# A change to a kernel

A Trainium2 kernel in Tile for eight cores. Each change is traced through the code before it is run; then its result is given, and at the end why.

## The inputs

From the reference program:

~~~python
kernel_name = 'mk_decoder_preln_d1_seqx_r4_6a5b68'
~~~

The reference program's inputs, by name, type and shape, before any split over the cores:

~~~text
x: bfloat16 [16, 256, 512]
ctx_2048: bfloat16 [16, 256, 512]
L0_attn_wq: bfloat16 [1024, 512]
L0_attn_wk: bfloat16 [256, 512]
L0_attn_wv: bfloat16 [128, 512]
L0_attn_wo: bfloat16 [512, 512]
L0_attn_lambda_q1: bfloat16 [16]
L0_attn_lambda_k1: bfloat16 [16]
L0_attn_lambda_q2: bfloat16 [16]
L0_attn_lambda_k2: bfloat16 [16]
L0_ffn_gate_w: bfloat16 [8, 512]
L0_ffn_w_gate: bfloat16 [8, 512, 352]
L0_ffn_w_up: bfloat16 [8, 512, 352]
L0_ffn_w_down: bfloat16 [8, 352, 512]
L0_ffn_sw_gate: bfloat16 [512, 1408]
L0_ffn_sw_up: bfloat16 [512, 1408]
L0_ffn_sw_down: bfloat16 [1408, 512]
L0_ffn_shared_gate_w: bfloat16 [512, 1]
~~~

## The kernel

This version passes the check below.

~~~python
import math
import numpy as np
import concourse.bass as bass
import concourse.tile as tile
from concourse import mybir
from concourse.libnrt import ArmIdentity, get_dma_mask_from_physical
F16 = mybir.dt.float16
F32 = mybir.dt.float32
BF = mybir.dt.bfloat16
ACT = mybir.ActivationFunctionType
ALU = mybir.AluOpType
U32 = mybir.dt.uint32
I32 = mybir.dt.int32
AX = mybir.AxisListType
BOUND = 60.0 * 60.0
LAMBDA_INIT = 0.8 - 0.6 * math.exp(-0.3 * 12)
def input_shard_spec():
    all8 = ("core_a", "core_b", "hbm")
    return {"x": (all8, None, None), "ctx_2048": (all8, None, None)}
def _tables():
    inv = 1.0 / 10000.0 ** (np.arange(0, 16, 2, dtype=np.float32) / 16)
    fr = np.arange(256, dtype=np.float32)[:, None] * inv[None]
    cos, sin = np.cos(fr), np.sin(fr)
    ck = np.concatenate([cos, cos], -1)
    sk = np.concatenate([-sin, sin], -1)
    tab = np.concatenate([ck * 0.25, sk * 0.25, ck, sk], -1).astype(np.float32).reshape(2, 128, 64)
    km = np.zeros((32, 128))
    qm = np.zeros((32, 128))
    for b in range(32):
        for t in range(4):
            km[b, 4 * b + t] = -(2.0 ** (-20 + 36 * t))
            qm[b, 4 * b + t] = 2.0 ** (-36 * t)
        qm[b, : 4 * b] = 2.0**36
    return np.concatenate(
        [np.eye(128), tab[0], tab[1], np.tile(km, (4, 1)), np.tile(qm, (4, 1))], -1
    ).astype(np.float32)
def _mix(*streams):
    live = [[g, n, 0] for g, n in streams]
    while live:
        s = min(live, key=lambda v: (v[2] + 1) / v[1])
        try:
            next(s[0])
            s[2] += 1
            yield
        except StopIteration:
            live.remove(s)
def _chain(*gens):
    for g in gens:
        yield from g
_PA = {}
def _core(node, logical):
    if not _PA:
        for k in range(512):
            a = ArmIdentity(k, n=512)
            _PA[a.node_id_4, a.logical] = a.pa
    return _PA[node, logical]
def kernel(tc, ins, outs):
    nc = tc.nc
    x_d, ctx_d = ins["x"], ins["ctx_2048"]
    const = nc.inline_tensor(_tables(), name="consts")
    CAP = 128
    NEXP = 8
    x1d = nc.dram_tensor("x1d", [4, 128, 512], F32)
    xgd = [nc.dram_tensor(f"xgd{b}", [NEXP * CAP + 128, 512], F16) for b in range(2)]
    ygd = [nc.dram_tensor(f"ygd{b}", [NEXP * CAP + 128, 512], BF) for b in range(2)]
    with tc.tile_pool(name="w", bufs=1) as wp, tc.tile_pool(name="s", bufs=1) as sp, tc.tile_pool(
        name="e", bufs=3
    ) as ep, tc.tile_pool(name="t", bufs=2) as tp, tc.tile_pool(name="q", bufs=4) as qp, tc.tile_pool(
        name="r3", bufs=3
    ) as rp3, tc.tile_pool(name="p2", bufs=6) as pp2, tc.tile_pool(
        name="ps", bufs=3, space=bass.MemoryType.PSUM
    ) as psS, tc.tile_pool(name="pm", bufs=2, space=bass.MemoryType.PSUM) as psM:
        x_sb = [sp.tile([128, 512], BF, name=f"x_sb{t}", tag=f"xy{t}") for t in range(4)]
        xv = x_d[:, :, :].rearrange("b (t p) f -> p (b t) f", p=128)
        for t in range(2):
            nc.sync.dma_start(out=x_sb[t][:], in_=xv[:, t, :])
        cst = tp.tile([128, 384], F32, name="cst", tag="pt")
        rope_t = wp.tile([128, 128], F32, name="rope_t")
        nc.sync.dma_start(out=cst[:, 0:128], in_=const[:, 0:128])
        nc.sync.dma_start(out=rope_t[:], in_=const[:, 128:256])
        nc.sync.dma_start(out=cst[:, 128:384], in_=const[:, 256:512])
        wnat = sp.tile([128, 15, 512], BF, name="wnat", tag="big")
        nc.sync.dma_start(out=wnat[:, 8:10], in_=ins["L0_attn_wk"][:, :].rearrange("(t p) f -> p t f", p=128))
        nc.sync.dma_start(out=wnat[:, 10:11], in_=ins["L0_attn_wv"][:, :].rearrange("(t p) f -> p t f", p=128))
        nc.sync.dma_start(out=wnat[:, 0:4], in_=ins["L0_attn_wq"][0:512, :].rearrange("(t p) f -> p t f", p=128))
        nc.sync.dma_start(out=wnat[:, 4:8], in_=ins["L0_attn_wq"][512:1024, :].rearrange("(t p) f -> p t f", p=128))
        for t in range(2, 4):
            nc.sync.dma_start(out=x_sb[t][:], in_=xv[:, t, :])
        nc.sync.dma_start(out=wnat[:, 11:15], in_=ins["L0_attn_wo"][:, :].rearrange("(t p) f -> p t f", p=128))
        ctx_sb = wp.tile([128, 4, 512], BF, name="ctx_sb")
        nc.sync.dma_start(out=ctx_sb[:], in_=ctx_d[:, :, :].rearrange("b (t p) f -> p (b t) f", p=128))
        lam = wp.tile([128, 4, 16], BF, name="lam")
        for i, n in enumerate(["q1", "k1", "q2", "k2"]):
            nc.sync.dma_start(out=lam[:, i, :], in_=ins["L0_attn_lambda_" + n][:].partition_broadcast(128))
        gw = wp.tile([8, 512], BF, name="gw")
        nc.sync.dma_start(out=gw[:], in_=ins["L0_ffn_gate_w"][:, :])
        gT = wp.tile([128, 4, 9], BF, name="gT")
        nc.sync.dma_start(out=gT[:, :, 8:9], in_=ins["L0_ffn_shared_gate_w"][:, :].rearrange("(k p) o -> p k o", p=128))
        s_g = wp.tile([128, 4, 1408], BF, name="s_g")
        s_u = wp.tile([128, 4, 1408], BF, name="s_u")
        s_d = wp.tile([128, 11, 512], BF, name="s_d")
        nc.sync.dma_start(out=s_g[:], in_=ins["L0_ffn_sw_gate"][:, :].rearrange("(k p) f -> p k f", p=128))
        nc.sync.dma_start(out=s_u[:], in_=ins["L0_ffn_sw_up"][:, :].rearrange("(k p) f -> p k f", p=128))
        nc.sync.dma_start(out=s_d[:], in_=ins["L0_ffn_sw_down"][:, :].rearrange("(k p) f -> p k f", p=128))
        zt = wp.tile([128, 512], F16, name="zt")
        nc.gpsimd.memset(zt[:], 0.0)
        for b in range(2):
            nc.sync.dma_start(
                out=xgd[b][:, :].rearrange("(a p) f -> p a f", p=128), in_=zt[:].unsqueeze(1).to_broadcast([128, NEXP + 1, 512])
            )
            nc.sync.dma_start(out=ygd[b][NEXP * CAP : NEXP * CAP + 128, :], in_=zt[:].bitcast(BF))
        def load_expert(e):
            wgu = ep.tile([128, 2, 4, 384], BF, name="wgu")
            wdn = ep.tile([128, 3, 512], BF, name="wdn")
            nc.gpsimd.memset(wgu[:, :, :, 352:384], 0.0)
            nc.sync.dma_start(out=wgu[:, 0, :, 0:352], in_=ins["L0_ffn_w_gate"][e, :, :].rearrange("(k p) f -> p k f", p=128))
            nc.sync.dma_start(out=wgu[:, 1, :, 0:352], in_=ins["L0_ffn_w_up"][e, :, :].rearrange("(k p) f -> p k f", p=128))
            nc.sync.dma_start(out=wdn[:, 0:2], in_=ins["L0_ffn_w_down"][e, 0:256, :].rearrange("(k p) f -> p k f", p=128))
            nc.sync.dma_start(out=wdn[0:96, 2], in_=ins["L0_ffn_w_down"][e, 256:352, :])
            return wgu, wdn
        idb = wp.tile([128, 128], BF, name="idb")
        idh = wp.tile([128, 128], F16, name="idh")
        km = wp.tile([128, 4, 128], BF, name="km")
        qm = wp.tile([128, 2, 128], BF, name="qm")
        nc.vector.tensor_copy(idb[:], cst[:, 0:128])
        nc.vector.tensor_copy(idh[:], cst[:, 0:128])
        nc.vector.tensor_copy(km[:], cst[:, 128:256].unsqueeze(1).to_broadcast([128, 4, 128]))
        nc.vector.tensor_copy(qm[:], cst[:, 256:384].unsqueeze(1).to_broadcast([128, 2, 128]))
        mhalf = wp.tile([128, 1], F32, name="mhalf")
        nc.vector.memset(mhalf[:], -0.5)
        onesf = wp.tile([128, 1], F32, name="onesf")
        nc.vector.memset(onesf[:], 1.0)
        onesb = wp.tile([128, 128], F16, name="onesb")
        nc.gpsimd.memset(onesb[:], 1.0)
        before = wp.tile([128, 128], F16, name="before")
        nc.gpsimd.affine_select(
            out=before[:], in_=onesb[:], pattern=[[1, 128]], compare_op=ALU.is_gt, fill=0.0, base=0, channel_multiplier=-1
        )
        iota8 = wp.tile([128, 8], F32, name="iota8")
        base8 = wp.tile([128, 8], F32, name="base8")
        nc.gpsimd.iota(iota8[:], pattern=[[1, 8]], base=0, channel_multiplier=0, allow_small_or_imprecise_dtypes=True)
        nc.gpsimd.iota(base8[:], pattern=[[CAP, 8]], base=0, channel_multiplier=0, allow_small_or_imprecise_dtypes=True)
        hsel = wp.tile([128, 4], BF, name="hsel")
        nc.gpsimd.memset(hsel[:], 0.0)
        for j in range(4):
            nc.gpsimd.memset(hsel[32 * j : 32 * j + 32, j : j + 1], 1.0)
        flag = wp.tile([128, 8], F32, name="flag")
        nc.vector.memset(flag[:], 0.0)
        kmax = wp.tile([4, 4], F32, name="kmax")
        lp = wp.tile([128, 2, 16], F32, name="lp")
        l12 = wp.tile([128, 2], F32, name="l12")
        nlam = wp.tile([128, 1], F32, name="nlam")
        def lambdas():
            nc.vector.tensor_tensor(lp[:], lam[:, 0:4:2, :], lam[:, 1:4:2, :], op=ALU.mult)
            nc.vector.tensor_reduce(l12[:], lp[:], axis=AX.X, op=ALU.add)
            nc.scalar.activation(l12[:], l12[:], ACT.Exp)
            nc.vector.tensor_tensor(nlam[:], l12[:, 1:2], l12[:, 0:1], op=ALU.subtract)
            nc.vector.tensor_scalar(nlam[:], nlam[:], -LAMBDA_INIT, 1.0 - LAMBDA_INIT, op0=ALU.add, op1=ALU.mult)
        def layernorm(dst, src, scale=1.0):
            st = tp.tile([128, 6], F32, name="st")
            mv = tp.tile([128, 2], F32, name="mv")
            rs = tp.tile([128, 1], F32, name="rs")
            nc.vector.bn_stats(st[:], src)
            nc.vector.bn_aggr(mv[:], st[:])
            nc.gpsimd.tensor_scalar(rs[:], mv[:, 1:2], 1e-5, None, op0=ALU.add)
            nc.gpsimd.tensor_tensor(rs[:], rs[:], mhalf[:], op=ALU.pow)
            if scale != 1.0:
                nc.gpsimd.tensor_scalar(rs[:], rs[:], scale, None, op0=ALU.mult)
            nc.vector.tensor_scalar(dst, src, mv[:, 0:1], rs[:], op0=ALU.subtract, op1=ALU.mult)
        def transpose_tok(dstT, src, tt):
            p = psM.tile([128, 4, 128], F16, name="pm")
            for k in range(4):
                nc.tensor.transpose(p[:, k, :], src[:, k * 128 : (k + 1) * 128], idh[:])
            nc.scalar.copy(dstT[:, :, tt * 128 : (tt + 1) * 128], p[:])
        wT = wp.tile([128, 4, 1408], BF, name="wT")
        woT = wp.tile([128, 4, 512], BF, name="woT")
        def tr_w(dst, t0, n, col0):
            for k in range(4):
                p = psM.tile([128, 512], BF, name="pm")
                for j in range(n):
                    nc.tensor.transpose(p[:, j * 128 : (j + 1) * 128], wnat[:, t0 + j, k * 128 : (k + 1) * 128], idb[:])
                o = dst[:, k, col0 : col0 + n * 128]
                if k % 2:
                    nc.scalar.copy(o, p[:, : n * 128])
                else:
                    nc.vector.tensor_copy(o, p[:, : n * 128])
        x1 = [sp.tile([128, 512], F32, name=f"x1_{t}") for t in range(4)]
        class Attention:
            def __init__(self, b):
                self.b = b
                self.qT = {}
            def cs(self, qt, i):
                return rope_t[:, qt * 64 + i * 16 : qt * 64 + i * 16 + 16]
            def rope(self, ps, nh, c, s):
                t1 = rp3.tile([128, nh, 16], F16, name="rt1", tag="rt")
                t2 = rp3.tile([128, nh, 2, 8], F16, name="rt2", tag="rt")
                pv = ps.rearrange("p (h d) -> p h d", d=16)
                pr = ps.rearrange("p (h a d) -> p h a d", a=2, d=8)
                nc.vector.tensor_tensor(t1[:], pv, c.unsqueeze(1).to_broadcast([128, nh, 16]), op=ALU.mult)
                for a in range(2):
                    nc.vector.tensor_tensor(
                        t2[:, :, a, :], pr[:, :, 1 - a, :],
                        s[:, a * 8 : a * 8 + 8].unsqueeze(1).to_broadcast([128, nh, 8]), op=ALU.mult,
                    )
                return t1, t2[:].rearrange("p h a d -> p h (a d)")
            def q_proj(self, i):
                qpad = self.qpad[i] = sp.tile([128, 2, 8, 4, 32], F16, name=f"qpad{i}")
                nc.gpsimd.memset(qpad[:], 0.0)
                for qt in range(2):
                    ps = psM.tile([128, 512], F32, name="pm")
                    for k in range(4):
                        nc.tensor.matmul(ps[:], self.xnT[:, k, qt * 128 : qt * 128 + 128], wT[:, k, i * 512 : i * 512 + 512], start=k == 0, stop=k == 3)
                    t1, t2 = self.rope(ps[:], 32, self.cs(qt, 0), self.cs(qt, 1))
                    for kvb in range(2):
                        o = qpad[:, qt, kvb * 4 : kvb * 4 + 4, :, 0:16].rearrange("p r j d -> p j r d")
                        a1 = t1[:, kvb * 16 : kvb * 16 + 16, :].rearrange("p (j r) d -> p j r d", r=4)
                        a2 = t2[:, kvb * 16 : kvb * 16 + 16, :].rearrange("p (j r) d -> p j r d", r=4)
                        nc.gpsimd.tensor_tensor(o, a1, a2, op=ALU.add)
                    yield
            def prologue(self):
                b = self.b
                self.xnT = rp3.tile([128, 4, 256], F16, name="xnT", tag="xT")
                self.qpad = {}
                kpad = sp.tile([128, 2, 4, 4, 32], F16, name="kpad")
                self.kT = tp.tile([128, 4, 256], F16, name="kT")
                self.vaug = tp.tile([128, 2, 8, 17], F16, name="vaug")
                nc.gpsimd.memset(kpad[:], 0.0)
                nc.gpsimd.memset(kpad[:, :, :, :, 16:17], 1.0)
                nc.gpsimd.memset(self.vaug[:, :, :, 16:17], 1.0)
                for qt in range(2):
                    xn = tp.tile([128, 512], F16, name="xn")
                    layernorm(xn[:], x_sb[b * 2 + qt][:])
                    transpose_tok(self.xnT, xn, qt)
                    yield
                if b == 0:
                    tr_w(wT, 8, 3, 1024)
                    tr_w(wT, 0, 4, 0)
                    tr_w(wT, 4, 4, 512)
                for qt in range(2):
                    ps = psM.tile([128, 512], F32, name="pm")
                    for k in range(4):
                        nc.tensor.matmul(ps[:, 0:384], self.xnT[:, k, qt * 128 : qt * 128 + 128], wT[:, k, 1024:1408], start=k == 0, stop=k == 3)
                    t1, t2 = self.rope(ps[:, 0:256], 16, self.cs(qt, 2), self.cs(qt, 3))
                    nc.gpsimd.tensor_tensor(
                        kpad[:, qt, :, :, 0:16].rearrange("p a j d -> p (a j) d"), t1[:], t2, op=ALU.add
                    )
                    nc.scalar.copy(self.vaug[:, qt, :, 0:16], ps[:, 256:384].rearrange("p (h d) -> p h d", d=16))
                    yield
                for qt in range(2):
                    p = psM.tile([128, 4, 128], F16, name="pm")
                    for a in range(4):
                        nc.tensor.transpose(p[:, a, :], kpad[:, qt, a].rearrange("p j d -> p (j d)"), idh[:])
                    nc.scalar.copy(self.kT[:, :, qt * 128 : qt * 128 + 128], p[:])
                    yield
                yield from self.q_proj(0)
            def q_transpose(self, s0):
                i, kvb = s0
                if s0 not in self.qT:
                    self.qT[s0] = qp.tile([128, 4, 256], F16, name="qT")
                for qt in range(2):
                    p = psM.tile([128, 4, 128], F16, name="pm")
                    for g in range(4):
                        nc.tensor.transpose(p[:, g, :], self.qpad[i][:, qt, kvb * 4 + g].rearrange("p j d -> p (j d)"), idh[:])
                    nc.scalar.copy(self.qT[s0][:, :, qt * 128 : qt * 128 + 128], p[:])
                    yield
            def pass1(self, s0):
                i, kvb = s0
                kb = i * 2 + kvb
                yield from self.q_transpose(s0)
                qT = self.qT[s0]
                for qt in range(2):
                    nk = 128 * (qt + 1)
                    gpb = 512 // nk
                    for g0 in range(0, 4, gpb):
                        for jp in range(2):
                            ps = psS.tile([128, 2, gpb, nk], F32, name="pss")
                            for j2 in range(2):
                                j = jp * 2 + j2
                                nc.tensor.matmul(
                                    ps[:, j2, :, nk - 128 : nk], qm[32 * j : 32 * j + 32, 0, :], km[32 * j : 32 * j + 32, 0:gpb, :],
                                    start=True, stop=False, tile_position=(32 * j, 0), skip_group_check=True,
                                )
                            for gg in range(gpb):
                                for j2 in range(2):
                                    j = jp * 2 + j2
                                    nc.tensor.matmul(
                                        ps[:, j2, gg, :], qT[32 * j : 32 * j + 32, g0 + gg, qt * 128 : qt * 128 + 128],
                                        self.kT[32 * j : 32 * j + 32, kb, 0:nk],
                                        start=False, stop=True, tile_position=(32 * j, 0), skip_group_check=True,
                                    )
                            nc.vector.tensor_reduce(
                                self.qpad[i][:, qt, kvb * 4 + g0 : kvb * 4 + g0 + gpb, jp * 2 : jp * 2 + 2, 16:17].rearrange("p g j o -> p j (g o)"),
                                ps[:], axis=AX.X, op=ALU.max, negate=True,
                            )
                            yield
                yield from self.q_transpose(s0)
            def pass2(self, s0):
                i, kvb = s0
                kb = i * 2 + kvb
                on = self.on_t[kvb]
                qT = self.qT[s0]
                for rp in range(2):
                    pts = []
                    for r2 in range(2):
                        rr = rp * 2 + r2
                        pt = tp.tile([128, 4, 384], F16, name="pt")
                        pts.append(pt)
                        for jp in range(2):
                            ps = psS.tile([128, 2, 512], F32, name="pss")
                            for j2 in range(2):
                                j = jp * 2 + j2
                                nc.tensor.matmul(
                                    ps[:, j2, 0:384].rearrange("p (t q) -> p t q", q=128)[:, 0:3:2, :],
                                    km[32 * j : 32 * j + 32, 0, :], qm[32 * j : 32 * j + 32],
                                    start=True, stop=False, tile_position=(32 * j, 0), skip_group_check=True,
                                )
                            for lo, hi, kc in ((256, 384, 128), (0, 256, 0)):
                                for j2 in range(2):
                                    j = jp * 2 + j2
                                    nc.tensor.matmul(
                                        ps[:, j2, lo:hi], self.kT[32 * j : 32 * j + 32, kb, kc : kc + 128], qT[32 * j : 32 * j + 32, rr, kc:256],
                                        start=False, stop=True, tile_position=(32 * j, 0), skip_group_check=True,
                                    )
                            nc.scalar.activation(pt[:, jp * 2 : jp * 2 + 2, :], ps[:, :, 0:384], ACT.Exp)
                            yield
                    av = psM.tile([128, 2, 4, 2, 17], F32, name="pm")
                    for r2 in range(2):
                        pt = pts[r2]
                        for j in range(4):
                            kv = kvb * 4 + j
                            nc.tensor.matmul(av[:, 0, j, r2, :], pt[:, j, 0:128], self.vaug[:, 0, kv, :], start=True, stop=True)
                            nc.tensor.matmul(av[:, 1, j, r2, :], pt[:, j, 128:256], self.vaug[:, 0, kv, :], start=True, stop=False)
                            nc.tensor.matmul(av[:, 1, j, r2, :], pt[:, j, 256:384], self.vaug[:, 1, kv, :], start=False, stop=True)
                    avf = av[:].rearrange("p t j r d -> p (t j r) d")
                    rc = tp.tile([128, 16], F32, name="rc")
                    nc.vector.reciprocal(rc[:], avf[:, :, 16])
                    nc.vector.tensor_scalar(rc[:], rc[:], (1.0 - LAMBDA_INIT) if i == 0 else nlam[:], None, op0=ALU.mult)
                    nc.vector.tensor_tensor(
                        on[:, i, rp], avf[:, :, 0:16], rc[:].unsqueeze(2).to_broadcast([128, 16, 16]), op=ALU.mult,
                    )
                    yield
                if i == 1:
                    for qt in range(2):
                        for rp in range(2):
                            a = [on[:, ii, rp, qt * 8 : qt * 8 + 8, :].rearrange("p (j r) d -> p j r d", r=2) for ii in range(2)]
                            nc.gpsimd.tensor_tensor(
                                self.o_tok[qt][:, kvb * 256 : kvb * 256 + 256].rearrange("p (j r d) -> p j r d", r=4, d=16)[:, :, rp * 2 : rp * 2 + 2, :],
                                a[0], a[1], op=ALU.add,
                            )
            def body(self):
                b = self.b
                self.o_tok = [tp.tile([128, 512], F16, name=f"o_tok{qt}") for qt in range(2)]
                self.on_t = [tp.tile([128, 2, 2, 16, 16], F16, name="on") for kvb in range(2)]
                st = [(0, 0), (0, 1), (1, 0), (1, 1)]
                yield from self.pass1(st[0])
                yield from _mix((self.pass2(st[0]), 10), (_chain(self.q_proj(1), self.pass1(st[1])), 12))
                yield from _mix((self.pass2(st[1]), 10), (self.pass1(st[2]), 10))
                yield from _mix((self.pass2(st[2]), 10), (self.pass1(st[3]), 10))
                yield from self.pass2(st[3])
                if b == 0:
                    tr_w(woT, 11, 4, 0)
                oT = rp3.tile([128, 4, 256], F16, name="oT", tag="xT")
                for qt in range(2):
                    transpose_tok(oT, self.o_tok[qt], qt)
                yield
                for qt in range(2):
                    ps = psM.tile([128, 512], F32, name="pm")
                    for k in range(4):
                        nc.tensor.matmul(ps[:], oT[:, k, qt * 128 : qt * 128 + 128], woT[:, k, :], start=k == 0, stop=k == 3)
                    nc.vector.tensor_tensor(x1[b * 2 + qt][:], ps[:], x_sb[b * 2 + qt][:], op=ALU.add)
                    nc.sync.dma_start(out=x1d[b * 2 + qt, :, :], in_=x1[b * 2 + qt][:])
                    yield
        def ctx_norms(tt):
            sq = tp.tile([128, 512], BF, name="sq")
            nc.gpsimd.tensor_tensor(sq[:], ctx_sb[:, tt, :], ctx_sb[:, tt, :], op=ALU.mult)
            p = psM.tile([4, 512], F32, name="pm")
            nc.tensor.matmul(p[:], hsel[:], sq[:], start=True, stop=True)
            nc.vector.tensor_reduce(kmax[:, tt : tt + 1], p[:], axis=AX.X, op=ALU.max)
        def cross_prep(tt):
            xn2 = tp.tile([128, 512], F16, name="xn2", tag="xn")
            layernorm(xn2[:], x1[tt][:], 32.0**-0.5)
            vT = tp.tile([128, 4, 4, 33], BF, name="vT")
            nc.gpsimd.memset(vT[:, :, :, 32:33], 1.0)
            p = psM.tile([128, 4, 4, 32], BF, name="pm")
            for nt in range(4):
                nc.tensor.transpose(p[:, nt].rearrange("p j c -> p (j c)"), ctx_sb[:, tt, nt * 128 : nt * 128 + 128], idb[:])
            nc.scalar.copy(vT[:, :, :, 0:32], p[:])
            return xn2, vT
        def cross_attention(tt, safe=False):
            xn2, vT = cross_prep(tt)
            yield
            if safe:
                mm = tp.tile([128, 4, 4, 32], F16, name="mm", tag="sq")
                nc.gpsimd.memset(mm[:], 0.0)
                for jp in range(2):
                    for mt in range(4):
                        ps = psS.tile([128, 2, 512], F32, name="pss")
                        for j2 in range(2):
                            j = jp * 2 + j2
                            nc.tensor.matmul(
                                ps[:, j2, :], xn2[32 * j : 32 * j + 32, mt * 128 : mt * 128 + 128], ctx_sb[32 * j : 32 * j + 32, tt, :],
                                start=True, stop=True, tile_position=(32 * j, 0),
                            )
                        nc.vector.tensor_reduce(
                            mm[:, mt, jp * 2 : jp * 2 + 2, 0:1].rearrange("p j o -> p (j o)"), ps[:], axis=AX.X, op=ALU.max, negate=True
                        )
                p = psM.tile([128, 4, 128], F16, name="pm")
                for mt in range(4):
                    nc.tensor.transpose(p[:, mt, :], mm[:, mt].rearrange("p j c -> p (j c)"), idh[:])
                mrow = tp.tile([128, 4, 128], F16, name="mrow", tag="a")
                nc.scalar.copy(mrow[:], p[:])
            else:
                sq = tp.tile([128, 512], BF, name="sq")
                nc.gpsimd.tensor_tensor(sq[:], xn2[:], xn2[:], op=ALU.mult)
                p = psM.tile([4, 512], F32, name="pm")
                nc.tensor.matmul(p[:], hsel[:], sq[:], start=True, stop=True)
                qmax = tp.tile([4, 1], F32, name="qmax")
                nc.vector.tensor_reduce(qmax[:], p[:], axis=AX.X, op=ALU.max)
                nc.vector.tensor_scalar(flag[0:4, tt : tt + 1], qmax[:], kmax[:, tt : tt + 1], BOUND, op0=ALU.mult, op1=ALU.is_ge)
            retT = tp.tile([128, 4, 128], F16, name="retT")
            for jp in range(2):
                p2s = []
                for nt in range(4):
                    p2 = pp2.tile([128, 2, 512], BF, name="p2")
                    p2s.append(p2)
                    ps = psS.tile([128, 2, 512], F32, name="pss")
                    if safe:
                        for j2 in range(2):
                            j = jp * 2 + j2
                            nc.tensor.matmul(
                                ps[:, j2, :], onesb[32 * j : 32 * j + 32, :], mrow[32 * j : 32 * j + 32].rearrange("p a c -> p (a c)"),
                                start=True, stop=False, tile_position=(32 * j, 0),
                            )
                    for j2 in range(2):
                        j = jp * 2 + j2
                        nc.tensor.matmul(
                            ps[:, j2, :], ctx_sb[32 * j : 32 * j + 32, tt, nt * 128 : nt * 128 + 128], xn2[32 * j : 32 * j + 32, :],
                            start=not safe, stop=True, tile_position=(32 * j, 0),
                        )
                    nc.scalar.activation(p2[:], ps[:], ACT.Exp)
                    yield
                av = psM.tile([128, 4, 2, 33], F32, name="pm")
                for j2 in range(2):
                    for mt in range(4):
                        for nt in range(4):
                            nc.tensor.matmul(
                                av[:, mt, j2, :], p2s[nt][:, j2, mt * 128 : mt * 128 + 128], vT[:, nt, jp * 2 + j2, :], start=nt == 0, stop=nt == 3
                            )
                rc = tp.tile([128, 4, 2], F32, name="rc2")
                nc.vector.reciprocal(rc[:], av[:, :, :, 32])
                nc.vector.tensor_tensor(
                    retT[:, :, jp * 64 : jp * 64 + 64].rearrange("p m (j c) -> p m j c", j=2), av[:, :, :, 0:32],
                    rc[:].unsqueeze(3).to_broadcast([128, 4, 2, 32]), op=ALU.mult,
                )
                yield
            p = psM.tile([128, 512], F16, name="pm")
            for mt in range(4):
                nc.tensor.transpose(p[:, mt * 128 : mt * 128 + 128], retT[:, mt, :], idh[:])
            nc.vector.tensor_tensor(x1[tt][:], x1[tt][:], p[:], op=ALU.add)
            yield
        class Ffn:
            def __init__(self, b):
                self.b = b
                self.w12 = sp.tile([128, 2, 2], F32, name=f"w12_{b}")
                self.sg = sp.tile([128, 2], F32, name=f"sg_{b}")
                self.slot = sp.tile([128, 2, 2], U32, name=f"slot_{b}")
                self.oh = sp.tile([128, 2, 2, 8], F32, name=f"oh_{b}")
            def route(self, sparse=True):
                b = self.b
                xn3T = self.xn3T = rp3.tile([128, 4, 256], F16, name="xn3T", tag="xT")
                xn3 = [sp.tile([128, 512], F16, name=f"xn3_{t2}") for t2 in range(2)]
                sel = tp.tile([128, 2, 8], F16, name="sel")
                oh, w12 = self.oh, self.w12
                for t2 in range(2):
                    layernorm(xn3[t2][:], x1[b * 2 + t2][:])
                    transpose_tok(xn3T, xn3[t2], t2)
                    ps = psM.tile([128, 9], F32, name="pm")
                    for k in range(4):
                        nc.tensor.matmul(ps[:], xn3T[:, k, t2 * 128 : t2 * 128 + 128], gT[:, k, :], start=k == 0, stop=k == 3)
                    lg = tp.tile([128, 9], F32, name="lg")
                    nc.vector.tensor_copy(lg[:], ps[:])
                    yield
                    m8 = tp.tile([128, 8], F32, name="m8")
                    nc.vector.max(m8[:], lg[:, 0:8])
                    mi = tp.tile([128, 8], U32, name="mi")
                    nc.vector.max_index(mi[:], m8[:], lg[:, 0:8])
                    mf = tp.tile([128, 2], F32, name="mf")
                    nc.vector.tensor_copy(mf[:], mi[:, 0:2])
                    nc.vector.tensor_tensor(
                        oh[:, t2], iota8[:].unsqueeze(1).to_broadcast([128, 2, 8]), mf[:].unsqueeze(2).to_broadcast([128, 2, 8]), op=ALU.is_equal
                    )
                    nc.vector.tensor_tensor(sel[:, t2], oh[:, t2, 0], oh[:, t2, 1], op=ALU.add)
                    d = tp.tile([128, 2], F32, name="d")
                    nc.vector.tensor_tensor(d[:], m8[:, 0:2], m8[:, 1::-1], op=ALU.subtract)
                    nc.scalar.activation(d[:], d[:], ACT.Tanh, scale=0.5)
                    nc.vector.tensor_scalar(w12[:, t2], d[:], 1.0, 0.25, op0=ALU.add, op1=ALU.mult)
                    g = tp.tile([128, 1], F32, name="g")
                    nc.scalar.activation(g[:], lg[:, 8:9], ACT.Tanh, scale=0.5)
                    nc.vector.tensor_scalar(self.sg[:, t2 : t2 + 1], g[:], 1.0, 0.25, op0=ALU.add, op1=ALU.mult)
                    yield
                if not sparse:
                    return
                for t2 in range(2):
                    ps = psM.tile([128, 8], F32, name="pm")
                    nc.tensor.matmul(ps[:], before[:], sel[:, t2], start=True, stop=t2 == 0)
                    if t2:
                        nc.tensor.matmul(ps[:], onesb[:], sel[:, 0], start=False, stop=True)
                    off = tp.tile([128, 8], F32, name="off")
                    nc.vector.tensor_tensor(off[:], ps[:], base8[:], op=ALU.add)
                    pr = tp.tile([128, 2, 8], F32, name="pr")
                    nc.vector.tensor_tensor(pr[:], oh[:, t2], off[:].unsqueeze(1).to_broadcast([128, 2, 8]), op=ALU.mult)
                    sl = tp.tile([128, 2], F32, name="sl")
                    nc.vector.tensor_reduce(sl[:], pr[:], axis=AX.X, op=ALU.add)
                    nc.vector.tensor_copy(self.slot[:, t2], sl[:])
                    for k in range(2):
                        nc.gpsimd.indirect_dma_start(
                            out=xgd[b][:, :], out_offset=bass.IndirectOffsetOnAxis(ap=self.slot[:, t2, k : k + 1], axis=0),
                            in_=xn3[t2][:], in_offset=None,
                        )
                    if t2 == 1:
                        tot = tp.tile([128, 8], F32, name="tot")
                        nc.vector.tensor_tensor(tot[:], ps[:], sel[:, 1], op=ALU.add)
                        mx = tp.tile([128, 1], F32, name="mx")
                        nc.vector.tensor_reduce(mx[:], tot[:], axis=AX.X, op=ALU.max)
                        nc.vector.tensor_scalar(flag[:, 4 + b : 5 + b], mx[:], CAP + 0.5, None, op0=ALU.is_ge)
                    yield
                xg = sp.tile([128, NEXP, 512], F16, name="xg", tag="big")
                self.xg = xg
                for h in range(2):
                    nc.sync.dma_start(
                        out=xg[:, 4 * h : 4 * h + 4, :], in_=xgd[b][h * 4 * CAP : (h + 1) * 4 * CAP, :].rearrange("(e p) f -> p e f", p=128)
                    )
                yield
            def act(self, ps, n, dst):
                th = tp.tile([128, 512], F32, name="th")
                nc.scalar.activation(th[:, :n], ps[:, 0, :n], ACT.Tanh, scale=0.5)
                a = tp.tile([128, 512], BF, name="a")
                nc.vector.scalar_tensor_tensor(a[:, :n], th[:, :n], 1.0, ps[:, 0, :n], op0=ALU.add, op1=ALU.mult)
                nc.vector.tensor_tensor(dst, a[:, :n], ps[:, 1, :n], op=ALU.mult)
            def shared(self):
                b = self.b
                hs = sp.tile([128, 11, 256], BF, name="hs")
                for t0 in range(0, 11, 2):
                    n = min(2, 11 - t0)
                    ps = psS.tile([128, 2, 512], F32, name="pss")
                    for w, sw in enumerate((s_g, s_u)):
                        for j in range(n):
                            for k in range(4):
                                nc.tensor.matmul(
                                    ps[:, w, j * 256 : j * 256 + 256], sw[:, k, (t0 + j) * 128 : (t0 + j) * 128 + 128], self.xn3T[:, k, :],
                                    start=k == 0, stop=k == 3,
                                )
                    self.act(ps, n * 256, hs[:, t0 : t0 + n, :].rearrange("p a c -> p (a c)"))
                    yield
                for t2 in range(2):
                    x = x1[b * 2 + t2]
                    acc = psM.tile([128, 512], F32, name="pm")
                    for t in range(11):
                        nc.tensor.matmul(acc[:], hs[:, t, t2 * 128 : t2 * 128 + 128], s_d[:, t, :], start=t == 0, stop=t == 10)
                    nc.vector.scalar_tensor_tensor(x[:], acc[:], self.sg[:, t2 : t2 + 1], x[:], op0=ALU.mult, op1=ALU.add)
                    yield
            def experts(self, order):
                b = self.b
                for e in order:
                    if e not in held:
                        held[e] = load_expert(e)
                    wgu, wdn = held[e]
                    p = psM.tile([128, 4, 128], F16, name="pm")
                    for k in range(4):
                        nc.tensor.transpose(p[:, k, :], self.xg[:, e, k * 128 : (k + 1) * 128], idh[:])
                    xgT = rp3.tile([128, 4, 128], F16, name="xgT")
                    nc.scalar.copy(xgT[:], p[:])
                    ps = psS.tile([128, 2, 512], F32, name="pss")
                    for w in range(2):
                        for t in range(3):
                            for k in range(4):
                                nc.tensor.matmul(
                                    ps[:, w, t * 128 : t * 128 + 128], wgu[:, w, k, t * 128 : t * 128 + 128], xgT[:, k, :], start=k == 0, stop=k == 3
                                )
                    h = rp3.tile([128, 3, 128], BF, name="h")
                    self.act(ps, 384, h[:].rearrange("p a c -> p (a c)"))
                    yield
                    acc = psM.tile([128, 512], F32, name="pm")
                    for t in range(3):
                        cols = 128 if t < 2 else 96
                        nc.tensor.matmul(acc[:], h[:cols, t, :], wdn[:cols, t, :], start=t == 0, stop=t == 2)
                    yo = rp3.tile([128, 512], BF, name="yo")
                    nc.scalar.copy(yo[:], acc[:])
                    nc.sync.dma_start(out=ygd[b][e * CAP : (e + 1) * CAP, :], in_=yo[:])
                    yield
            def final(self):
                b = self.b
                for t2 in range(2):
                    x = x1[b * 2 + t2]
                    r = [tp.tile([128, 512], BF, name=f"r{k}") for k in range(2)]
                    for k in range(2):
                        nc.gpsimd.indirect_dma_start(
                            out=r[k][:], out_offset=None, in_=ygd[b][:, :],
                            in_offset=bass.IndirectOffsetOnAxis(ap=self.slot[:, t2, k : k + 1], axis=0),
                        )
                    nc.vector.scalar_tensor_tensor(x[:], r[0][:], self.w12[:, t2, 0:1], x[:], op0=ALU.mult, op1=ALU.add)
                    nc.vector.scalar_tensor_tensor(ys[b * 2 + t2][:], r[1][:], self.w12[:, t2, 1:2], x[:], op0=ALU.mult, op1=ALU.add)
                    yield
            def dense(self):
                b = self.b
                cw = tp.tile([128, 2, 8], F32, name="cw")
                for t2 in range(2):
                    nc.vector.tensor_scalar(cw[:, t2], self.oh[:, t2, 0], self.w12[:, t2, 0:1], None, op0=ALU.mult)
                    nc.vector.scalar_tensor_tensor(cw[:, t2], self.oh[:, t2, 1], self.w12[:, t2, 1:2], cw[:, t2], op0=ALU.mult, op1=ALU.add)
                for e in range(8):
                    wgu, wdn = load_expert(e)
                    hh = [rp3.tile([128, 256], BF, name="h") for t in range(3)]
                    for t in range(3):
                        ps = psS.tile([128, 2, 512], F32, name="pss")
                        for w in range(2):
                            for k in range(4):
                                nc.tensor.matmul(
                                    ps[:, w, 0:256], wgu[:, w, k, t * 128 : t * 128 + 128], self.xn3T[:, k, :], start=k == 0, stop=k == 3
                                )
                        self.act(ps, 256, hh[t][:])
                    for t2 in range(2):
                        x = x1[b * 2 + t2]
                        acc = psM.tile([128, 512], F32, name="pm")
                        for t in range(3):
                            cols = 128 if t < 2 else 96
                            nc.tensor.matmul(acc[:], hh[t][:cols, t2 * 128 : t2 * 128 + 128], wdn[:cols, t, :], start=t == 0, stop=t == 2)
                        nc.vector.scalar_tensor_tensor(
                            x[:] if e < 7 else ys[b * 2 + t2][:], acc[:], cw[:, t2, e : e + 1], x[:], op0=ALU.mult, op1=ALU.add
                        )
                yield
        held = {}
        def run(g):
            for _ in g:
                pass
        A = [Attention(0), Attention(1)]
        run(A[0].prologue())
        lambdas()
        run(_mix((A[0].body(), 58), (A[1].prologue(), 30)))
        p = psM.tile([128, 4, 8], BF, name="pm")
        for k in range(4):
            nc.tensor.transpose(p[:, k, :], gw[:, k * 128 : (k + 1) * 128], idb[0:8, 0:8])
        nc.vector.tensor_copy(gT[:, :, 0:8], p[:])
        for tt in range(4):
            ctx_norms(tt)
        F = [Ffn(0), Ffn(1)]
        ys = [sp.tile([128, 512], BF, name=f"y{t}", tag=f"xy{t}") for t in range(4)]
        run(
            _mix(
                (_chain(A[1].body(), cross_attention(2), cross_attention(3), F[1].route()), 91),
                (_chain(cross_attention(0), cross_attention(1), F[0].route(), F[0].shared(), F[0].experts(range(8)), F[0].final()), 61),
            )
        )
        for e in range(5):
            held.pop(e)
        run(_chain(F[1].shared(), F[1].experts(range(7, -1, -1)), F[1].final()))
        fs = wp.tile([128, 1], F32, name="fs")
        nc.vector.tensor_reduce(fs[:], flag[:], axis=AX.X, op=ALU.add)
        pf = psM.tile([1, 1], F32, name="pm")
        nc.tensor.matmul(pf[:], fs[:], onesf[:], start=True, stop=True)
        fi = wp.tile([1, 1], I32, name="fi")
        nc.vector.tensor_copy(fi[:], pf[:])
        rv = nc.values_load(fi[0:1, 0:1], min_val=0, max_val=1024)
        with tc.If(rv > 0):
            for tt in range(4):
                nc.sync.dma_start(out=x1[tt][:], in_=x1d[tt, :, :])
                run(cross_attention(tt, safe=True))
            for b in range(2):
                run(_chain(F[b].route(sparse=False), F[b].shared(), F[b].dense()))
        land = [nc.dram_tensor(f"land{t}", [8, 128, 512], BF) for t in range(4)]
        ov = outs[0][:, :, :].rearrange("(r b) (t p) f -> p r (b t) f", b=2, p=128)
        inc = 0
        for lg in range(1, 8):
            inc += bin(get_dma_mask_from_physical(_core(0, lg).phys, _core(0, 0).phys)).count("1")
        with tc.collective(replica_groups=[list(range(8))], shared_outs=[l[:, :, :] for l in land], sems=4) as cc:
            for t in range(4):
                for arm in tc.SwitchCoreId([mybir.EngineType.Pool, mybir.EngineType.SP], n=512):
                    rank = arm.logical % 8
                    if rank == 0:
                        if t == 0:
                            cc.wait_entry_barrier(synchronizes=[l[:, :, :] for l in land])
                        nc.sync.dma_start(out=ov[:, 0, t, :], in_=ys[t][:])
                        cc.wait_inc(cc.sems[t], inc, acquire=[land[t][:, :, :]])
                        nc.sync.dma_start(out=ov[:, 1:8, t, :], in_=land[t][1:8].rearrange("r p f -> p r f"))
                    else:
                        to = _core(arm.node_id_4, arm.logical - rank)
                        cc.remote_dma(
                            land[t][rank], ys[t][:], remote_sem=cc.sems[t], pid=to.pnc, routing_id=to.rid,
                            dma_engine_mask=get_dma_mask_from_physical(arm.pa.phys, to.phys),
                        )
~~~

## The check

Each version is built for the chip and then run in the instruction-level simulator with its race detector on. The run must end, and the outputs must be finite and agree with the reference within bounds. A version can fail by a data race, a semaphore race, a deadlock, NaN or inf, wrong values, a read of memory that it has not written, or a refusal by the build. The simulator fills memory that was never written with NaN and refuses most reads of bytes that still belong to an earlier tile. Tile gives a tile its slot at its first write; tiles of one tag take their slots in the order in which the code first writes them, while other ready work may be reordered; a deadlock over slots is found when the kernel is built.

## Change 1, to the kernel above

~~~diff
--- before.py
+++ after.py
@@ -253,6 +253,7 @@
                     nc.scalar.copy(self.kT[:, :, qt * 128 : qt * 128 + 128], p[:])
                     yield
                 yield from self.q_proj(0)
+                self.start()
             def q_transpose(self, s0):
                 i, kvb = s0
                 if s0 not in self.qT:
@@ -347,16 +348,11 @@
                                 self.o_tok[qt][:, kvb * 256 : kvb * 256 + 256].rearrange("p (j r d) -> p j r d", r=4, d=16)[:, :, rp * 2 : rp * 2 + 2, :],
                                 a[0], a[1], op=ALU.add,
                             )
-            def body(self):
-                b = self.b
+            def start(self):
                 self.o_tok = [tp.tile([128, 512], F16, name=f"o_tok{qt}") for qt in range(2)]
                 self.on_t = [tp.tile([128, 2, 2, 16, 16], F16, name="on") for kvb in range(2)]
-                st = [(0, 0), (0, 1), (1, 0), (1, 1)]
-                yield from self.pass1(st[0])
-                yield from _mix((self.pass2(st[0]), 10), (_chain(self.q_proj(1), self.pass1(st[1])), 12))
-                yield from _mix((self.pass2(st[1]), 10), (self.pass1(st[2]), 10))
-                yield from _mix((self.pass2(st[2]), 10), (self.pass1(st[3]), 10))
-                yield from self.pass2(st[3])
+            def epilogue(self):
+                b = self.b
                 if b == 0:
                     tr_w(woT, 11, 4, 0)
                 oT = rp3.tile([128, 4, 256], F16, name="oT", tag="xT")
@@ -561,10 +557,10 @@
                     yield
             def experts(self, order):
                 b = self.b
-                for e in order:
+                def up(e):
                     if e not in held:
                         held[e] = load_expert(e)
-                    wgu, wdn = held[e]
+                    wgu = held[e][0]
                     p = psM.tile([128, 4, 128], F16, name="pm")
                     for k in range(4):
                         nc.tensor.transpose(p[:, k, :], self.xg[:, e, k * 128 : (k + 1) * 128], idh[:])
@@ -579,7 +575,9 @@
                                 )
                     h = rp3.tile([128, 3, 128], BF, name="h")
                     self.act(ps, 384, h[:].rearrange("p a c -> p (a c)"))
-                    yield
+                    return h
+                def down(e, h):
+                    wdn = held[e][1]
                     acc = psM.tile([128, 512], F32, name="pm")
                     for t in range(3):
                         cols = 128 if t < 2 else 96
@@ -587,7 +585,16 @@
                     yo = rp3.tile([128, 512], BF, name="yo")
                     nc.scalar.copy(yo[:], acc[:])
                     nc.sync.dma_start(out=ygd[b][e * CAP : (e + 1) * CAP, :], in_=yo[:])
-                    yield
+                prev = None
+                for e in order:
+                    h = up(e)
+                    yield
+                    if prev is not None:
+                        down(*prev)
+                        yield
+                    prev = e, h
+                down(*prev)
+                yield
             def final(self):
                 b = self.b
                 for t2 in range(2):
@@ -633,20 +640,30 @@
             for _ in g:
                 pass
         A = [Attention(0), Attention(1)]
+        F = [Ffn(0), Ffn(1)]
+        st = [(0, 0), (0, 1), (1, 0), (1, 1)]
+        def setup():
+            p = psM.tile([128, 4, 8], BF, name="pm")
+            for k in range(4):
+                nc.tensor.transpose(p[:, k, :], gw[:, k * 128 : (k + 1) * 128], idb[0:8, 0:8])
+            nc.vector.tensor_copy(gT[:, :, 0:8], p[:])
+            for tt in range(4):
+                ctx_norms(tt)
+                yield
         run(A[0].prologue())
         lambdas()
-        run(_mix((A[0].body(), 58), (A[1].prologue(), 30)))
-        p = psM.tile([128, 4, 8], BF, name="pm")
-        for k in range(4):
-            nc.tensor.transpose(p[:, k, :], gw[:, k * 128 : (k + 1) * 128], idb[0:8, 0:8])
-        nc.vector.tensor_copy(gT[:, :, 0:8], p[:])
-        for tt in range(4):
-            ctx_norms(tt)
-        F = [Ffn(0), Ffn(1)]
+        run(_chain(A[0].pass1(st[0]), A[0].pass1(st[1])))
+        run(
+            _mix(
+                (_chain(*[A[0].pass2(t) for t in st], A[0].epilogue()), 44),
+                (_chain(A[0].q_proj(1), A[0].pass1(st[2]), A[0].pass1(st[3]), A[1].prologue(), setup(), A[1].pass1(st[0]), A[1].pass1(st[1])), 56),
+            )
+        )
         ys = [sp.tile([128, 512], BF, name=f"y{t}", tag=f"xy{t}") for t in range(4)]
         run(
             _mix(
-                (_chain(A[1].body(), cross_attention(2), cross_attention(3), F[1].route()), 91),
+                (_chain(*[A[1].pass2(t) for t in st], A[1].epilogue(), cross_attention(2), cross_attention(3), F[1].route()), 71),
+                (_chain(A[1].q_proj(1), A[1].pass1(st[2]), A[1].pass1(st[3])), 60),
                 (_chain(cross_attention(0), cross_attention(1), F[0].route(), F[0].shared(), F[0].experts(range(8)), F[0].final()), 61),
             )
         )
~~~

### Trace

1. Hunks, in order.
 - `prologue` gains `self.start()` after its last `yield from`.
 - `body` splits into `start` (tags `o_tok0`, `o_tok1` and `on`, pool `t`) and `epilogue` (`oT` on tag `xT`, `wnat`, `woT`, `x1`, `x1d`).
 - `experts` becomes `up`/`down` with one expert of lag. It touches `held`, `wgu`/`wdn` (3 slots), `h` (3 slots), `pm`, `pss`, `xgT`, `yo`, `ygd`.
 - The driver moves `F` earlier, turns the gate transposes and `ctx_norms` into `setup()`, and rebuilds both `_mix` calls. This touches `qT` (4 slots), `qpad0/1`, `kpad`, `kT`, `vaug`, `xT`, `xn`, `p2`, `kmax`, `gT`.
 - No shape, semaphore, DMA or matmul flag changes.

2. Real step counts.
 - `q_proj` yields 2.
 - `pass1`: 2 + (2 for qt=0, 4 for qt=1) + 2 = 10.
 - `pass2`: 2 × (4 + 1) = 10.
 - `epilogue`: 1 + 2 = 3. `prologue`: 2+2+2+2 = 8. `setup`: 4.
 - Cross attention: 1 + 2 × 5 + 1 = 12. `route`: 4 + 2 + 1 = 7. `shared`: 6 + 2 = 8.
 - `experts`: 8 ups, 7 downs and the last down = 16, as before. `final`: 2.
 - Mix 1 therefore has 43 (weight 44) against 2+20+8+4+20 = 54 (weight 56).
 - Mix 2 has 40+3+24+7 = 74 (weight 71), 22 (weight 60) and 24+7+8+16+2 = 57 (weight 61).

3. Does a `pass2` start before its `qT` holds the second `q_transpose`? `qT = self.qT[s0]` would raise a KeyError or read the version without the max.
 - Mix 1: st[0] and st[1] were finished by the preceding `run`. pass2(st[2]) starts at step 21, 21/44 = 0.477, where stream two has taken about 26 steps. pass1(st[2]) ends at 12 and pass1(st[3]) at 22.
 - Mix 2: step 21 is 21/71 = 0.296, where stream two has taken 17 of its steps; 12 are needed. pass2(st[3]) at 31/71 = 0.437 gives 26; 22 are needed.
 - A[1]'s st[0] and st[1] close in mix 1, which `run` exhausts. The order holds by margins of 4 or more steps.

4. `qT` has four slots, and A[0] now fills all four while A[1] begins.
 - The fifth first write (A[1] st[0]) comes at stream-two step 35, 35/56 = 0.625, with stream one near 27. pass2(st[0]) and pass2(st[1]) of A[0] are emitted by step 20.
 - The sixth comes at step 45, with stream one near 35, so st[2] is also past.
 - The seventh and eighth are in mix 2, when every A[0] tile has had its last read emitted.
 - Each write needs a release whose readers stand earlier in the code, so no cycle over slots forms.

5. Is `qpad0` (one slot) retaken too early? A[1]'s prologue writes it through `q_proj(0)`. The readers and max writers of A[0]'s `qpad0` are pass1 of st[0] and st[1], both before mix 1. `qpad1` of A[1] is written in mix 2, after A[0]'s pass1(st[3]). `kpad` of A[0] is last read in its own prologue. `kT` and `vaug` have two slots for two batches.

6. `start()` calls `tile()` for A[1]'s `on` and `o_tok` while A[0]'s are live. The slot is taken at the first write, not at the call. A[1] writes `on` in mix 2's pass2, and A[0]'s last reads are the `nc.gpsimd.tensor_tensor` adds closing pass2(st[3]) in mix 1. `_chain` resumes that generator past its last yield before `epilogue`, so those adds are traced. The attributes exist: `start()` runs when the prologue is exhausted, directly or when `_chain` moves on to `setup()`.

7. Tag `xT`, three slots. Before the `tc.If`, first writes run A[0].xnT, A[1].xnT, A[0].oT, F[0].xn3T (stream-three step 25), A[1].oT (step 41, fraction 41/71 = 0.577), F[1].xn3T. A[0].xnT dies at A[0]'s `q_proj(1)`; A[1].xnT at the first two steps of mix 2's middle stream. At A[1].oT only F[0].xn3T need be live. F[1].xn3T needs a third slot at most, and A[0].oT is long dead.

8. Tag `big`, one slot: `wnat`, F[0].xg, F[1].xg. `tr_w(woT, 11, 4, 0)` reads `wnat` in A[0].epilogue in mix 1; F[0].xg is written in mix 2. F[1].xg is the last step of a 74-step stream. F[0] ends at 57/61 = 0.934, where stream one is at about 66, before `F[1].route()` starts at step 68. So F[0]'s expert reads are emitted first. The same margin covers `xn3_0`, `xn3_1` and `hs`.

9. `p2` has six slots and one cross attention uses four at a time, so two running together would need eight. Cross 0 and 1 end at 24/61 = 0.393; cross 2 starts at 44/71 = 0.62. They do not meet. `xn` and `vT` stay within two for the same reason.

10. Experts, first pass: up0, up1, down0, up2, down1, up3, down2. `load_expert(3)` needs a slot of each tag: `wgu0` was last read by up0, `wdn0` by down0, both earlier. A middle trip repeats this: up6 follows down4. The tail gives up7, down6, down7.

11. Second pass with 5, 6, 7 resident: up7, up6, down7, up5, down6, up4, down5. Could `load_expert(4)` wait on `wdn5`, whose reader comes later? Slots come from a free pool, and `wdn7` and `wdn6` have been released by down7 and down6. Even if the wait fell on `wdn5`, down5 needs only `h` of expert 5 and `wdn5`, neither depending on expert 4's down weights, and up4 needs only `wgu4`, whose DMAs are issued before `wdn4`'s. No cycle. `held.pop` for 0 to 4 finds its keys, and 5 to 7 stay valid.

12. `h` carries across a yield: the previous one plus the new one is two of three slots. `xgT` and `yo` stay within one trip. Does `final` gather `ygd` before the last expert's store? `down(*prev)` stands before the generator ends, so the store is traced before `indirect_dma_start` on the same DRAM tensor. The ragged last tile still reads `wdn[:cols]` with 96 rows, the rows the loader wrote.

13. PSUM: 3 × 2 `pss` banks plus 2 `pm` banks make 8. No `pm` or `pss` tile is held over a yield in the new streams: `up` finishes both before returning `h`, `down` takes its own `acc`. The Trainium skill warns that a `first_mm` clears a whole bank's written bits on its quadrants; two live tiles never share a bank, and the order of matmuls inside each tile is unchanged.

14. Moved reads. `gT` and `kmax` are written in `setup()` in mix 1 and first read in mix 2. `x1[0]` and `x1[1]` come from A[0].epilogue in mix 1, before cross 0. `nlam` is written by `lambdas()` before any pass2. `ys` shares `xy0..3` with `x_sb`; `ys[2]` and `ys[3]` are written only after A[1].epilogue. `F` merely makes tiles earlier; their first writes are unmoved. SBUF gains no tag or larger tile.

15. Weighing: the change reorders emission and leaves every operand and sum alone. The riskiest new access is `load_expert(4)` between up5 and down5; the slots freed by `down(*prev)` for experts 7 and 6 close it. Next is the fifth `qT`, closed by pass2 of A[0] st[0] being emitted some 17 steps earlier. No fault remains, so a pass is forecast.

Verdict before the run: it passes the check (chance of passing: 88 in 100).

### Result

The version passed the check.

## Why change 1 passed

A near version produced NaN or inf:

~~~text
concourse.bass_interp.WorkerFailure: Worker process crashed during simulation: 1 (exit code 1), 2 (exit code 1), 3 (exit code 1), 4 (exit code 1), 5 (exit code 1), 6 (exit code 1), 7 (exit code 1), 8 (exit code 1)
Worker 1 raised bass_rust.NonfiniteError: the PE array's copy of I-2228's weights has 1575 nonfinite elements, 9.613037109375%
(The other workers' errors are in this exception's `raised`, and on stderr.)
~~~

From that version to this one:

~~~diff
--- before.py
+++ after.py
@@ -664,5 +664,5 @@
             _mix(
                 (_chain(*[A[1].pass2(t) for t in st], A[1].epilogue(), cross_attention(2), cross_attention(3), F[1].route()), 71),
-                (_chain(A[1].q_proj(1), A[1].pass1(st[2]), A[1].pass1(st[3])), 35),
+                (_chain(A[1].q_proj(1), A[1].pass1(st[2]), A[1].pass1(st[3])), 60),
                 (_chain(cross_attention(0), cross_attention(1), F[0].route(), F[0].shared(), F[0].experts(range(8)), F[0].final()), 61),
             )
~~~

The easiest place to break is the order in which `_mix` emits `pass2` against `pass1`. Tile orders accesses by the traced program order, so a `pass2` traced before the second `q_transpose` legally reads the earlier contents of `qT`, and no race or missing name flags it.

In the second mix `pass2(st[2])` opens at stream-one step 21, at 21/71 = 0.296. With weight 60 the middle stream has then taken 17 steps, and `q_proj(1)` plus `pass1(st[2])` need 12. `pass2(st[3])` opens at 31/71 = 0.437, after all 22 middle steps.

With weight 35 the middle stream has taken 10 steps at the first point: the maxima are in `qpad`, but both steps of the second `q_transpose` are missing. At the second point it has taken 15 of 22. The tile exists from the first `q_transpose`, so no KeyError arises. The rows of `qT` that come from column 16 of `qpad1` still hold the memset zero taken by the first `q_transpose`, so the `1.0` column of `kpad` subtracts no row maximum.

`Exp` into the F16 tile `pt` then likely overflows, and `pt` is the stationary operand of the `av` matmuls. The message fits: 1575 of 128 × 128 = 16384 weights is 9.613 %. It does not say which matmul I-2228 is. The rule comes from the code and Tile's program-order tracking.

On a chip. No chip run of this version is shown, and a pass in the simulator leaves that open.

The trace in hindsight. The forecast was right, and step 3 decided it: it asked whether `pass2` would "read the version without the max" and counted 17 steps against 12, which recounts correctly.

Step 3 is false in "gives 26; 22 are needed": the middle stream has only 22 steps, as step 2 counted, and is exhausted by then. The 4 in "margins of 4 or more steps" is that 26 less 22 and falls with it; the 17 against 12 leaves 5. The conclusion that the order holds stands.

Step 15 ranks `load_expert(4)` as "the riskiest new access". The near run shows that the mix weight, which step 3 had closed 17 against 12, was a risk to rank beside it; it does not measure the slot margin.

Step 11 leaned partly on how free slots are chosen. The clean build and run settle that doubt, and the `qT` slot doubt of step 4, for the checker.

To carry over. When generators are interleaved by weights, count for each consumer how many producer steps are emitted before it opens, up to the last rewrite of the shared tile. A reader that opens after the tile's first write but before its last rewrite gets the older contents without any race or missing name.
